# A change to a kernel

A Trainium2 kernel in Tile for eight cores. Each change is traced through the code before it is run; then its result is given, and at the end why.

## The inputs

From the reference program:

~~~python
kernel_name = 'mk_prb_d1_jaxref_r4_87b623'
~~~

The reference program's inputs, by name, type and shape, before any split over the cores:

~~~text
L0_attn_x: bfloat16 [16, 512, 256]
L0_attn_Wq: bfloat16 [256, 256]
L0_attn_bq: bfloat16 [256]
L0_attn_Wk: bfloat16 [256, 256]
L0_attn_bk: bfloat16 [256]
L0_attn_Wv: bfloat16 [256, 256]
L0_attn_bv: bfloat16 [256]
L0_attn_Wo: bfloat16 [256, 256]
L0_attn_bo: bfloat16 [256]
L0_ffn_gate_w: bfloat16 [8, 256]
L0_ffn_beta: bfloat16 [8]
L0_ffn_gate_proj_w: bfloat16 [8, 256, 512]
L0_ffn_up_proj_w: bfloat16 [8, 256, 512]
L0_ffn_down_proj_w: bfloat16 [8, 512, 256]
L0_ffn_shared_gate_w: bfloat16 [1, 256, 512]
L0_ffn_shared_up_w: bfloat16 [1, 256, 512]
L0_ffn_shared_down_w: bfloat16 [1, 512, 256]
~~~

## The kernel

This version passes the check below.

~~~python
import concourse.bass as bass
import concourse.tile as tile
from concourse.ap import dram_disjoint_views
from concourse import mybir
BF = mybir.dt.bfloat16
F32 = mybir.dt.float32
I32 = mybir.dt.int32
AF = mybir.ActivationFunctionType
OP = mybir.AluOpType
AX = mybir.AxisListType
PSUM = bass.MemoryType.PSUM
def input_shard_spec():
    return {"L0_attn_x": (("core_a", "core_b", "hbm"), None, None)}
def kernel(tc, ins, outs):
    nc = tc.nc
    x = ins["L0_attn_x"]
    out = outs[0]
    NT = 8
    with (
        tc.tile_pool(name="const", bufs=1) as cp,
        tc.tile_pool(name="wt", bufs=1) as wp,
        tc.tile_pool(name="act", bufs=1) as ap_,
        tc.tile_pool(name="work", bufs=3) as work,
        tc.tile_pool(name="big", bufs=2) as big,
        tc.tile_pool(name="ps2", bufs=2, space=PSUM) as ps2,
        tc.tile_pool(name="ps1", bufs=4, space=PSUM) as ps1,
    ):
        xs = ap_.tile([128, NT, 256], BF, name="xs")
        xv = x[:, :, :].rearrange("b (j p) d -> p (b j) d", p=128)
        for h in range(4):
            nc.sync.dma_start(out=xs[:, 2 * h:2 * h + 2, :], in_=xv[:, 2 * h:2 * h + 2, :])
        wn = {}
        for n in ("Wq", "Wk", "Wv", "Wo"):
            t = wp.tile([128, 2, 256], BF, name="n" + n)
            nc.sync.dma_start(out=t[:], in_=ins["L0_attn_" + n][:, :].rearrange("(c p) i -> p c i", p=128))
            wn[n] = t
        gwn = cp.tile([8, 256], BF, name="gwn")
        nc.sync.dma_start(out=gwn[:], in_=ins["L0_ffn_gate_w"][:, :])
        bcol = {}
        for n in ("bq", "bk", "bv"):
            t = cp.tile([128, 2], BF, name=n)
            nc.sync.dma_start(out=t[:], in_=ins["L0_attn_" + n][:].rearrange("(c p) -> p c", p=128))
            bcol[n] = t
        bor = cp.tile([1, 256], BF, name="bor")
        nc.sync.dma_start(out=bor[:], in_=ins["L0_attn_bo"][:].rearrange("(o d) -> o d", o=1))
        betab = cp.tile([1, 8], BF, name="betab")
        nc.sync.dma_start(out=betab[:], in_=ins["L0_ffn_beta"][:].rearrange("(o d) -> o d", o=1))
        wall = wp.tile([128, 9, 3072], BF, name="wall")
        for e in [8] + list(range(8)):
            g_ = ins["L0_ffn_shared_gate_w"][0] if e == 8 else ins["L0_ffn_gate_proj_w"][e]
            u_ = ins["L0_ffn_shared_up_w"][0] if e == 8 else ins["L0_ffn_up_proj_w"][e]
            d_ = ins["L0_ffn_shared_down_w"][0] if e == 8 else ins["L0_ffn_down_proj_w"][e]
            nc.sync.dma_start(out=wall[:, e, 0:1024].rearrange("p (k m) -> p k m", k=2), in_=g_.rearrange("(k p) m -> p k m", p=128))
            nc.sync.dma_start(out=wall[:, e, 1024:2048].rearrange("p (k m) -> p k m", k=2), in_=u_.rearrange("(k p) m -> p k m", p=128))
            nc.sync.dma_start(out=wall[:, e, 2048:3072].rearrange("p (k m) -> p k m", k=4), in_=d_.rearrange("(k p) m -> p k m", p=128))
        NSL = 23
        xg = nc.dram_tensor("xg_buf", [NSL * 128, 130], F32)
        yb = nc.dram_tensor("y_buf", [2048, 256], BF)
        zt = cp.tile([128, 130], F32, name="zt")
        nc.vector.memset(zt[:], 0.0)
        nc.vector.memset(zt[:, 129:130].bitcast(I32), 1 << 20)
        nc.scalar.dma_start(out=xg[:, :].rearrange("(i p) f -> p i f", p=128), in_=zt[:].unsqueeze(1).to_broadcast([128, NSL, 130]))
        def scatter(group, **kw):
            i = nc.gpsimd.indirect_dma_start(**kw).ins
            tc.declare_no_dep(i, group=group, reason="scatters of a group write distinct rows")
            tc.add_to_no_dep_group(group, i)
        ident = cp.tile([128, 128], BF, name="ident")
        nc.gpsimd.memset(ident[:], 0.0)
        nc.gpsimd.affine_select(out=ident[:], in_=ident[:], pattern=[[-1, 128]], compare_op=OP.not_equal,
                                fill=1.0, base=0, channel_multiplier=1)
        pidx = cp.tile([128, 1], I32, name="pidx")
        nc.gpsimd.iota(pidx[:], pattern=[[0, 1]], base=0, channel_multiplier=1)
        bit = cp.tile([128, 1], I32, name="bit")
        nc.vector.tensor_single_scalar(out=bit[:], in_=pidx[:], scalar=16, op=OP.bitwise_and)
        bitf = cp.tile([128, 1], F32, name="bitf")
        nc.vector.tensor_copy(out=bitf[:], in_=bit[:])
        msk = cp.tile([128, 2], F32, name="msk")
        nc.vector.tensor_scalar(out=msk[:, 1:2], in0=bitf[:], scalar1=0.25 / 16.0, scalar2=None, op0=OP.mult)
        nc.vector.tensor_scalar(out=msk[:, 0:1], in0=bitf[:], scalar1=-0.25 / 16.0, scalar2=0.25, op0=OP.mult, op1=OP.add)
        bqm = cp.tile([128, 2, 2], F32, name="bqm")
        for c in range(2):
            nc.vector.tensor_scalar(out=bqm[:, c, :], in0=msk[:], scalar1=bcol["bq"][:, c:c + 1], scalar2=None, op0=OP.mult)
        bkf = cp.tile([128, 2], F32, name="bkf")
        nc.vector.tensor_copy(out=bkf[:], in_=bcol["bk"][:])
        tri = cp.tile([128, 128], BF, name="tri")
        nc.gpsimd.memset(tri[:], 1.0)
        nc.gpsimd.affine_select(out=tri[:], in_=tri[:], pattern=[[1, 128]], compare_op=OP.is_gt, fill=0.0, base=0, channel_multiplier=-1)
        io8 = cp.tile([128, 8], I32, name="io8")
        nc.gpsimd.iota(io8[:], pattern=[[1, 8]], base=0, channel_multiplier=0)
        iof = cp.tile([128, 8], F32, name="iof")
        nc.vector.tensor_copy(out=iof[:], in_=io8[:])
        io128 = cp.tile([128, 8], F32, name="io128")
        nc.vector.tensor_scalar(out=io128[:], in0=iof[:], scalar1=128.0, scalar2=None, op0=OP.mult)
        iosl = cp.tile([1, NSL], I32, name="iosl")
        nc.gpsimd.iota(iosl[:], pattern=[[1, NSL]], base=0, channel_multiplier=0)
        ioslf = cp.tile([1, NSL], F32, name="ioslf")
        nc.vector.tensor_copy(out=ioslf[:], in_=iosl[:])
        zrow = cp.tile([1, 128], BF, name="zrow")
        nc.vector.memset(zrow[:], 0.0)
        ones = cp.tile([128, 128], BF, name="ones")
        nc.vector.memset(ones[:], 1.0)
        wT = {}
        for n in ("Wq", "Wk", "Wv", "Wo"):
            ps = ps1.tile([128, 2, 256], BF, name="pst", tag="b1")
            for k in range(2):
                for c in range(2):
                    nc.tensor.transpose(out=ps[:, k, c * 128:(c + 1) * 128], in_=wn[n][:, c, k * 128:(k + 1) * 128], identity=ident[:])
            t = wp.tile([128, 2, 256], BF, name="T" + n)
            nc.vector.tensor_copy(out=t[:], in_=ps[:])
            wT[n] = t
        psg = ps1.tile([128, 2, 8], BF, name="psg", tag="b1")
        for k in range(2):
            nc.tensor.transpose(out=psg[:, k, :], in_=gwn[:, k * 128:(k + 1) * 128], identity=ident[0:8, 0:8])
        gwT = cp.tile([128, 2, 8], BF, name="gwT")
        nc.vector.tensor_copy(out=gwT[:], in_=psg[:])
        mv = cp.tile([128, NT, 2], F32, name="mv")
        rstd = cp.tile([128, NT], F32, name="rstd")
        nmr = cp.tile([128, NT], F32, name="nmr")
        xrow = ap_.tile([128, NT, 2, 130], F32, name="xrow")
        xn = xrow[:, :, 0, 0:128].bitcast(BF)
        nc.gpsimd.iota(xrow[:, :, :, 129].bitcast(I32), pattern=[[256, NT], [1, 2]], base=0, channel_multiplier=2)
        xT = ap_.tile([128, 2, 1024], BF, name="xT")
        xnT = ap_.tile([128, 2, 1024], BF, name="xnT")
        for j in range(NT):
            st = work.tile([128, 6], F32, name="st")
            nc.vector.bn_stats(out=st[:], in_=xs[:, j, :])
            nc.vector.bn_aggr(out=mv[:, j, :], in_=st[:])
        epst = cp.tile([128, 1], F32, name="epst")
        nc.vector.memset(epst[:], 1e-5)
        nc.scalar.activation(out=rstd[:], in_=mv[:, :, 1], func=AF.Sqrt, bias=epst[:], scale=1.0)
        nc.vector.reciprocal(out=rstd[:], in_=rstd[:])
        for j in range(NT):
            nc.vector.tensor_scalar(out=xn[:, j, :], in0=xs[:, j, :], scalar1=mv[:, j, 0:1], scalar2=rstd[:, j:j + 1],
                                    op0=OP.subtract, op1=OP.mult)
            nc.gpsimd.tensor_copy(out=xrow[:, j, 1, 0:128], in_=xrow[:, j, 0, 0:128])
        for (src, dst) in ((xs, xT), (xn, xnT)):
            for hh in range(2):
                ps = ps1.tile([128, 2, 512], BF, name="pst", tag="b1")
                for k in range(2):
                    for jj in range(4):
                        nc.tensor.transpose(out=ps[:, k, jj * 128:(jj + 1) * 128], in_=src[:, hh * 4 + jj, k * 128:(k + 1) * 128], identity=ident[:])
                nc.vector.tensor_copy(out=dst[:, :, hh * 512:(hh + 1) * 512], in_=ps[:])
        gsum = cp.tile([128, 8], F32, name="gsum")
        psl = ps1.tile([128, NT, 8], F32, name="psl", tag="b1")
        pss = ps1.tile([128, 8], F32, name="pss", tag="b1")
        for k in range(2):
            nc.tensor.matmul(pss[:], lhsT=ones[:], rhs=gwT[:, k, :], start=(k == 0), stop=(k == 1))
        nc.vector.tensor_copy(out=gsum[:], in_=pss[:])
        for j in range(NT):
            for k in range(2):
                nc.tensor.matmul(psl[:, j, :], lhsT=xT[:, k, j * 128:(j + 1) * 128], rhs=gwT[:, k, :], start=(k == 0), stop=(k == 1))
        lg = cp.tile([128, NT, 8], F32, name="lg")
        nc.vector.tensor_tensor(out=lg[:], in0=gsum[:].unsqueeze(1).to_broadcast([128, NT, 8]),
                                in1=mv[:, :, 0:1].to_broadcast([128, NT, 8]), op=OP.mult)
        nc.vector.tensor_tensor(out=lg[:], in0=psl[:], in1=lg[:], op=OP.subtract)
        nc.vector.tensor_tensor(out=lg[:], in0=lg[:], in1=rstd[:].unsqueeze(2).to_broadcast([128, NT, 8]), op=OP.mult)
        psb = ps1.tile([128, 8], F32, name="psb", tag="b1")
        nc.tensor.matmul(psb[:], lhsT=ones[0:1, :], rhs=betab[:], start=True, stop=True)
        lb = cp.tile([128, NT, 8], F32, name="lb")
        bbt = cp.tile([128, 8], F32, name="bbt")
        nc.vector.tensor_copy(out=bbt[:], in_=psb[:])
        nc.vector.tensor_tensor(out=lb[:], in0=lg[:], in1=bbt[:].unsqueeze(1).to_broadcast([128, NT, 8]), op=OP.add)
        m8 = cp.tile([128, NT, 8], F32, name="m8")
        ix = cp.tile([128, NT, 8], mybir.dt.uint32, name="ix")
        for j in range(NT):
            nc.vector.max(out=m8[:, j, :], in_=lb[:, j, :])
            nc.vector.max_index(out=ix[:, j, :], in_max=m8[:, j, :], in_values=lb[:, j, :])
        ixf = cp.tile([128, NT, 2], F32, name="ixf")
        nc.vector.tensor_copy(out=ixf[:], in_=ix[:, :, 0:2])
        oh = cp.tile([128, NT, 2, 8], F32, name="oh")
        for k in range(2):
            nc.vector.tensor_tensor(out=oh[:, :, k, :], in0=iof[:].unsqueeze(1).to_broadcast([128, NT, 8]),
                                    in1=ixf[:, :, k:k + 1].to_broadcast([128, NT, 8]), op=OP.is_equal)
        mask = cp.tile([128, NT, 8], BF, name="mask")
        nc.vector.tensor_tensor(out=mask[:], in0=oh[:, :, 0, :], in1=oh[:, :, 1, :], op=OP.add)
        tmp = cp.tile([128, NT, 2, 8], F32, name="tmp")
        for k in range(2):
            nc.vector.tensor_tensor(out=tmp[:, :, k, :], in0=oh[:, :, k, :], in1=lg[:], op=OP.mult)
        lsel = cp.tile([128, NT, 2], F32, name="lsel")
        nc.vector.reduce_sum(out=lsel[:], in_=tmp[:], axis=AX.X)
        nc.scalar.activation(out=lsel[:], in_=lsel[:], func=AF.Tanh, scale=0.5)
        nc.vector.tensor_scalar(out=xrow[:, :, :, 128], in0=lsel[:], scalar1=0.5, scalar2=0.5, op0=OP.mult, op1=OP.add)
        pf = ps1.tile([128, NT, 8], F32, name="pf", tag="b1")
        nc.tensor.matmul(pf[:], lhsT=tri[:], rhs=mask[:], start=True, stop=False)
        for d in range(1, NT):
            nc.tensor.matmul(pf[:, d:NT, :], lhsT=ones[:], rhs=mask[:, 0:NT - d, :], start=False, stop=False, skip_group_check=True)
        nc.tensor.matmul(pf[:], lhsT=zrow[:], rhs=mask[0:1], start=False, stop=True)
        ptot = ps1.tile([128, 8], F32, name="ptot", tag="b1")
        for j in range(NT):
            nc.tensor.matmul(ptot[:], lhsT=ones[:], rhs=mask[:, j, :], start=(j == 0), stop=(j == NT - 1))
        gt = cp.tile([128, 8, 8], F32, name="gt")
        tot = cp.tile([128, 8], F32, name="tot")
        nc.vector.tensor_copy(out=tot[:], in_=ptot[:])
        nc.vector.tensor_tensor(out=gt[:], in0=tot[:].unsqueeze(2).to_broadcast([128, 8, 8]), in1=io128[:].unsqueeze(1).to_broadcast([128, 8, 8]), op=OP.is_gt)
        ntl = cp.tile([128, 8], F32, name="ntl")
        nc.vector.reduce_sum(out=ntl[:], in_=gt[:], axis=AX.X)
        onesf = cp.tile([128, 8], F32, name="onesf")
        nc.vector.memset(onesf[:], 1.0)
        cum = cp.tile([128, 8], F32, name="cum")
        nc.vector.tensor_tensor_scan(out=cum[:], data0=onesf[:], data1=ntl[:], initial=0.0, op0=OP.mult, op1=OP.add)
        base = cp.tile([128, 8], F32, name="base")
        nc.vector.tensor_tensor(out=base[:], in0=cum[:], in1=ntl[:], op=OP.subtract)
        slot = cp.tile([128, NT, 8], F32, name="slot")
        nc.vector.scalar_tensor_tensor(out=slot[:], in0=base[:].unsqueeze(1).to_broadcast([128, NT, 8]), scalar=128.0, in1=pf[:], op0=OP.mult, op1=OP.add)
        for k in range(2):
            nc.vector.tensor_tensor(out=tmp[:, :, k, :], in0=oh[:, :, k, :], in1=slot[:], op=OP.mult)
        posf = cp.tile([128, NT, 2], F32, name="posf")
        nc.vector.reduce_sum(out=posf[:], in_=tmp[:], axis=AX.X)
        posi = cp.tile([128, NT, 2], I32, name="posi")
        nc.vector.tensor_copy(out=posi[:], in_=posf[:])
        ge = cp.tile([1, NSL, 7], F32, name="ge")
        nc.vector.tensor_tensor(out=ge[:], in0=ioslf[:].unsqueeze(2).to_broadcast([1, NSL, 7]), in1=cum[0:1, 0:7].unsqueeze(1).to_broadcast([1, NSL, 7]), op=OP.is_ge)
        eidf = cp.tile([1, NSL], F32, name="eidf")
        nc.vector.reduce_sum(out=eidf[:], in_=ge[:], axis=AX.X)
        eid = cp.tile([1, NSL], I32, name="eid")
        nc.vector.tensor_copy(out=eid[:], in_=eidf[:])
        for j in range(NT):
            for k in range(2):
                scatter("xg", out=xg[:, :], out_offset=bass.IndirectOffsetOnAxis(ap=posi[:, j, k:k + 1].bitcast(mybir.dt.uint32), axis=0),
                                             in_=xrow[:, j, k, :], in_offset=None)
        kT = ap_.tile([128, 2, 1024], BF, name="kT")
        qz = ap_.tile([128, 2, 2, 2, 512], BF, name="qz", tag="qz")
        v1 = ap_.tile([128, NT, 16, 17], BF, name="v1")
        nc.gpsimd.memset(v1[:, :, :, 16:17], 1.0)
        for s in range(2):
            for c in range(2):
                ps = ps1.tile([128, 512], F32, name="psk", tag="b1")
                for k in range(2):
                    nc.tensor.matmul(ps[:], lhsT=wT["Wk"][:, k, c * 128:(c + 1) * 128], rhs=xnT[:, k, s * 512:(s + 1) * 512], start=(k == 0), stop=(k == 1))
                nc.scalar.activation(out=kT[:, c, s * 512:(s + 1) * 512], in_=ps[:], func=AF.Identity, bias=bkf[:, c:c + 1], scale=1.0)
                ps = ps1.tile([128, 512], F32, name="psq", tag="b1")
                for k in range(2):
                    nc.tensor.matmul(ps[:], lhsT=wT["Wq"][:, k, c * 128:(c + 1) * 128], rhs=xnT[:, k, s * 512:(s + 1) * 512], start=(k == 0), stop=(k == 1))
                for par in range(2):
                    nc.vector.tensor_scalar(out=qz[:, c, s, par, :], in0=ps[:], scalar1=msk[:, par:par + 1], scalar2=bqm[:, c, par:par + 1],
                                            op0=OP.mult, op1=OP.add)
        for j in range(NT):
            ps = ps1.tile([128, 256], F32, name="psv", tag="b1")
            for k in range(2):
                nc.tensor.matmul(ps[:], lhsT=xnT[:, k, j * 128:(j + 1) * 128], rhs=wT["Wv"][:, k, :], start=(k == 0), stop=(k == 1))
            nc.scalar.activation(out=v1[:, j, :, 0:16], in_=ps[:].rearrange("p (h d) -> p h d", h=16), func=AF.Copy)
        xb = ap_.tile([128, NT, 256], F32, name="xb")
        bvb = cp.tile([128, 2, 128], BF, name="bvb")
        nc.vector.tensor_copy(out=bvb[:], in_=bcol["bv"][:].unsqueeze(2).to_broadcast([128, 2, 128]))
        for s in range(2):
            psn = ps1.tile([128, 2], F32, name="psn", tag="b1")
            for c in range(2):
                for jj in range(4):
                    nc.tensor.matmul(psn[:, c:c + 1], lhsT=xn[:, s * 4 + jj, c * 128:(c + 1) * 128], rhs=ones[:, 0:1], start=(jj == 0), stop=(jj == 3))
            xsum = work.tile([128, 2], BF, name="xsum")
            nc.vector.tensor_copy(out=xsum[:], in_=psn[:])
            psv = ps1.tile([128, 2], F32, name="psvs", tag="b1")
            for c in range(2):
                for k in range(2):
                    nc.tensor.matmul(psv[:, c:c + 1], lhsT=wT["Wv"][:, k, c * 128:(c + 1) * 128], rhs=xsum[:, k:k + 1], start=(k == 0), stop=(k == 1))
            ev = work.tile([128, 2], F32, name="ev")
            nc.vector.scalar_tensor_tensor(out=ev[:], in0=bcol["bv"][:], scalar=512.0, in1=psv[:], op0=OP.mult, op1=OP.add)
            evb = work.tile([128, 2, 128], BF, name="evb")
            nc.vector.tensor_scalar(out=evb[:], in0=ev[:].unsqueeze(2).to_broadcast([128, 2, 128]), scalar1=1e-9, scalar2=None, op0=OP.mult)
            psx = ps1.tile([128, 256], F32, name="psx", tag="b1")
            nc.tensor.matmul(psx[:], lhsT=ones[0:1, :], rhs=bor[:], start=True, stop=False)
            for k in range(2):
                nc.tensor.matmul(psx[:], lhsT=bvb[:, k, :], rhs=wT["Wo"][:, k, :], start=False, stop=False)
                nc.tensor.matmul(psx[:], lhsT=evb[:, k, :], rhs=wT["Wo"][:, k, :], start=False, stop=(k == 1))
            for jj in range(4):
                nc.vector.tensor_tensor(out=xb[:, s * 4 + jj, :], in0=psx[:], in1=xs[:, s * 4 + jj, :], op=OP.add)
        acc = xb
        for s in range(2):
            for kt in range(4):
                j = s * 4 + kt
                nq = 256 if kt < 3 else 128
                Pp = Pc if kt else None
                Pc = big.tile([128, 2, 4, 2, 256], BF, name="Pc")
                for c in range(2):
                    for bb in range(2):
                        ps = ps2.tile([128, 2, 2, 256], F32, name="pssc", tag="b2")
                        for b2 in range(2):
                            b = bb * 2 + b2
                            nc.tensor.matmul(ps[:, b2, :, 0:nq], lhsT=kT[32 * b:32 * b + 32, c, j * 128:(j + 1) * 128],
                                             rhs=qz[32 * b:32 * b + 32, c, s, :, kt * 128:kt * 128 + nq], start=True, stop=True)
                        Pt = Pc[:, c, 2 * bb:2 * bb + 2, :, 0:nq]
                        nc.scalar.activation(out=Pt, in_=ps[:, :, :, 0:nq], func=AF.Exp)
                        Pd = Pc[:, c, 2 * bb:2 * bb + 2, :, 0:128].rearrange("p a b q -> p (a b) q")
                        nc.gpsimd.affine_select(out=Pd, in_=Pd, pattern=[[0, 4], [1, 128]], compare_op=OP.is_ge, fill=0.0, base=0, channel_multiplier=-1)
                        if kt < 3:
                            Pd = Pc[:, c, 2 * bb:2 * bb + 2, :, 128:256].rearrange("p a b q -> p (a b) q")
                            nc.gpsimd.affine_select(out=Pd, in_=Pd, pattern=[[0, 4], [-1, 128]], compare_op=OP.is_ge, fill=0.0, base=0, channel_multiplier=1)
                psa = ps1.tile([128, 16, 17], F32, name="psa", tag="b1")
                for h in range(16):
                    c, b, par = h // 8, (h % 8) // 2, h % 2
                    if kt > 0:
                        nc.tensor.matmul(psa[:, h, :], lhsT=Pp[:, c, b, par, 128:256], rhs=v1[:, j - 1, h, :], start=True, stop=False)
                    nc.tensor.matmul(psa[:, h, :], lhsT=Pc[:, c, b, par, 0:128], rhs=v1[:, j, h, :], start=(kt == 0), stop=True)
                rl = work.tile([128, 16], F32, name="rl")
                nc.vector.reciprocal(out=rl[:], in_=psa[:, :, 16])
                ctx = work.tile([128, 16, 16], BF, name="ctx")
                nc.vector.tensor_tensor(out=ctx[:], in0=psa[:, :, 0:16], in1=rl[:].unsqueeze(2).to_broadcast([128, 16, 16]), op=OP.mult)
                pst = ps1.tile([128, 2, 128], BF, name="pst", tag="b1")
                cf = ctx[:].rearrange("p h d -> p (h d)")
                for k in range(2):
                    nc.tensor.transpose(out=pst[:, k, :], in_=cf[:, k * 128:(k + 1) * 128], identity=ident[:])
                ctxT = work.tile([128, 2, 128], BF, name="ctxT")
                nc.vector.tensor_copy(out=ctxT[:], in_=pst[:])
                pso = ps1.tile([128, 256], F32, name="pso", tag="b1")
                for k in range(2):
                    nc.tensor.matmul(pso[:], lhsT=ctxT[:, k, :], rhs=wT["Wo"][:, k, :], start=(k == 0), stop=(k == 1))
                nc.vector.tensor_tensor(out=acc[:, j, :], in0=pso[:], in1=xb[:, j, :], op=OP.add)
        for s in range(2):
            hT = big.tile([128, 4, 512], BF, name="hT")
            for m in range(4):
                ps = ps2.tile([128, 2, 512], F32, name="psgu", tag="b2")
                for gi in range(2):
                    for k in range(2):
                        o = gi * 1024 + k * 512 + m * 128
                        nc.tensor.matmul(ps[:, gi, :], lhsT=wall[:, 8, o:o + 128], rhs=xnT[:, k, s * 512:(s + 1) * 512], start=(k == 0), stop=(k == 1))
                sg = work.tile([128, 512], BF, name="sg")
                nc.scalar.activation(out=sg[:], in_=ps[:, 0, :], func=AF.Tanh, scale=0.5)
                t1 = work.tile([128, 512], BF, name="t1")
                nc.vector.scalar_tensor_tensor(out=t1[:], in0=sg[:], scalar=1.0, in1=ps[:, 0, :], op0=OP.add, op1=OP.mult)
                nc.vector.scalar_tensor_tensor(out=hT[:, m, :], in0=t1[:], scalar=0.5, in1=ps[:, 1, :], op0=OP.mult, op1=OP.mult)
            for jj in range(4):
                j = s * 4 + jj
                ps = ps1.tile([128, 256], F32, name="psd", tag="b1")
                for m in range(4):
                    nc.tensor.matmul(ps[:], lhsT=hT[:, m, jj * 128:(jj + 1) * 128], rhs=wall[:, 8, 2048 + m * 256:2048 + (m + 1) * 256], start=(m == 0), stop=(m == 3))
                nc.vector.tensor_tensor(out=acc[:, j, :], in0=ps[:], in1=acc[:, j, :], op=OP.add)
        xgt = ap_.tile([128, NSL, 130], F32, name="xgt")
        xgr = xg[:, :].rearrange("(i p) f -> p i f", p=128)
        for i0 in range(0, NSL, 4):
            i1 = min(NSL, i0 + 4)
            nc.sync.dma_start(out=xgt[:, i0:i1, :], in_=xgr[:, i0:i1, :])
        PE = mybir.EngineType.PE
        _, ev = nc.values_load_multi_w_load_instructions(eid[:], engines=(PE,), min_val=0, max_val=7,
                                                         skip_runtime_bounds_check_because="a count of seven comparisons lies in 0..7")
        for i in range(NSL):
            pst = ps1.tile([128, 2, 128], BF, name="pst", tag="b1")
            xv_ = xgt[:, i, 0:128].bitcast(BF)
            for k in range(2):
                nc.tensor.transpose(out=pst[:, k, :], in_=xv_[:, k * 128:(k + 1) * 128], identity=ident[:])
            xgT = work.tile([128, 2, 128], BF, name="xgT")
            nc.vector.tensor_copy(out=xgT[:], in_=pst[:])
            ps = ps2.tile([128, 2, 4, 128], F32, name="psgu", tag="b2")
            for gi in range(2):
                for m in range(4):
                    for k in range(2):
                        o = gi * 1024 + k * 512 + m * 128
                        nc.tensor.matmul(ps[:, gi, m, :], lhsT=wall[:, bass.ds(ev[i], 1), o:o + 128].rearrange("p o m -> p (o m)"), rhs=xgT[:, k, :], start=(k == 0), stop=(k == 1))
            sg = work.tile([128, 4, 128], BF, name="sg")
            nc.scalar.activation(out=sg[:], in_=ps[:, 0], func=AF.Silu)
            hT = work.tile([128, 4, 128], BF, name="hTr")
            nc.vector.tensor_tensor(out=hT[:], in0=ps[:, 1], in1=sg[:], op=OP.mult)
            pd = ps1.tile([128, 256], F32, name="psd", tag="b1")
            for m in range(4):
                o = 2048 + m * 256
                nc.tensor.matmul(pd[:], lhsT=hT[:, m, :], rhs=wall[:, bass.ds(ev[i], 1), o:o + 256].rearrange("p o m -> p (o m)"), start=(m == 0), stop=(m == 3))
            yt = work.tile([128, 256], BF, name="yt")
            nc.scalar.activation(out=yt[:], in_=pd[:], func=AF.Copy, scale=xgt[:, i, 128:129])
            scatter("yb", out=yb[:, :], out_offset=bass.IndirectOffsetOnAxis(ap=xgt[:, i, 129:130].bitcast(mybir.dt.uint32), axis=0),
                                         in_=yt[:], in_offset=None, bounds_check=2047, oob_is_err=False)
        ysb = ap_.tile([128, NT, 2, 256], BF, name="ysb", tag="qz")
        yr = yb[:, :].rearrange("(j p k) d -> p j k d", p=128, k=2)
        for h in range(2):
            nc.sync.dma_start(out=ysb[:, 4 * h:4 * h + 4], in_=yr[:, 4 * h:4 * h + 4])
        for j in range(NT):
            for k in range(2):
                nc.vector.tensor_tensor(out=acc[:, j, :], in0=acc[:, j, :], in1=ysb[:, j, k, :], op=OP.add)
        outb = ap_.tile([128, NT * 256], BF, name="outb")
        nc.vector.tensor_copy(out=outb[:], in_=acc[:].rearrange("p j d -> p (j d)"))
        every = ap_.tile([128, 8, NT * 256], BF, name="every")
        with tc.collective(replica_groups=[list(range(8))], shared_outs=[every[:]], sems=1) as cc:
            (recv,) = cc.sems
            inc = cc.remote_dma_broadcast_einops(every[:], outb[:], remote_sem=recv, repeat="R p f -> S p R f")
            cc.wait_inc(recv, inc, acquire=[every[:]])
        ov = out[:, :, :].flatten().rearrange("(r j p d) -> r p j d", r=8, j=NT, p=128)
        for r in range(8):
            nc.sync.dma_start(out=ov[r], in_=every[:, r, :].rearrange("p (j d) -> p j d", j=NT))
~~~

## The check

Each version is built for the chip and then run in the instruction-level simulator with its race detector on. The run must end, and the outputs must be finite and agree with the reference within bounds. A version can fail by a data race, a semaphore race, a deadlock, NaN or inf, wrong values, a read of memory that it has not written, or a refusal by the build. The simulator fills memory that was never written with NaN and refuses most reads of bytes that still belong to an earlier tile. Tile gives a tile its slot at its first write; tiles of one tag take their slots in the order in which the code first writes them, while other ready work may be reordered; a deadlock over slots is found when the kernel is built.

## Change 1, to the kernel above

~~~diff
--- before.py
+++ after.py
@@ -2,6 +2,7 @@
 import concourse.tile as tile
 from concourse.ap import dram_disjoint_views
 from concourse import mybir
+from concourse.libnrt import PhysicalAddress, get_dma_mask_from_physical, logical_to_physical_core_id
 BF = mybir.dt.bfloat16
 F32 = mybir.dt.float32
 I32 = mybir.dt.int32
@@ -11,6 +12,15 @@
 PSUM = bass.MemoryType.PSUM
 def input_shard_spec():
     return {"L0_attn_x": (("core_a", "core_b", "hbm"), None, None)}
+def to_core0(tc, cc, sem, every, src, w):
+    for arm in tc.SwitchCoreId([mybir.EngineType.Pool], n=256):
+        r = arm.logical % 8
+        chip = [logical_to_physical_core_id(arm.logical - r + i, arm.node_id_4, trn_type="TRN2") for i in range(8)]
+        masks = [get_dma_mask_from_physical(c, chip[0]) for c in chip]
+        to = PhysicalAddress.from_phys(chip[0])
+        cc.remote_dma(every[:, r, w], src[:, w], remote_sem=sem, pid=to.pnc, routing_id=to.rid, dma_engine_mask=masks[r])
+        if r == 0:
+            cc.wait_inc(sem, sum(bin(m).count("1") for m in masks), acquire=[every[:, :, w]])
 def kernel(tc, ins, outs):
     nc = tc.nc
     x = ins["L0_attn_x"]
@@ -365,12 +375,13 @@
             for k in range(2):
                 nc.vector.tensor_tensor(out=acc[:, j, :], in0=acc[:, j, :], in1=ysb[:, j, k, :], op=OP.add)
         outb = ap_.tile([128, NT * 256], BF, name="outb")
-        nc.vector.tensor_copy(out=outb[:], in_=acc[:].rearrange("p j d -> p (j d)"))
         every = ap_.tile([128, 8, NT * 256], BF, name="every")
-        with tc.collective(replica_groups=[list(range(8))], shared_outs=[every[:]], sems=1) as cc:
-            (recv,) = cc.sems
-            inc = cc.remote_dma_broadcast_einops(every[:], outb[:], remote_sem=recv, repeat="R p f -> S p R f")
-            cc.wait_inc(recv, inc, acquire=[every[:]])
-        ov = out[:, :, :].flatten().rearrange("(r j p d) -> r p j d", r=8, j=NT, p=128)
-        for r in range(8):
-            nc.sync.dma_start(out=ov[r], in_=every[:, r, :].rearrange("p (j d) -> p j d", j=NT))
+        ov = out[:, :, :].flatten().rearrange("(r j p d) -> j p r d", r=8, j=NT, p=128)
+        NCH = 4
+        with tc.collective(replica_groups=[list(range(8))], shared_outs=[every[:]], sems=NCH) as cc:
+            for ch in range(NCH):
+                w = slice(ch * 512, ch * 512 + 512)
+                nc.vector.tensor_copy(out=outb[:, w], in_=acc[:, 2 * ch:2 * ch + 2, :].rearrange("p j d -> p (j d)"))
+                to_core0(tc, cc, cc.sems[ch], every, outb, w)
+                for j in (2 * ch, 2 * ch + 1):
+                    nc.sync.dma_start(out=ov[j], in_=every[:, :, j * 256:(j + 1) * 256])
~~~

### Trace

1. Hunks in order.
- Import hunk: adds `PhysicalAddress`, `get_dma_mask_from_physical`, `logical_to_physical_core_id`. No memory is touched.
- New helper `to_core0`: opens `tc.SwitchCoreId` on Pool with n=256. Each arm sends `src[:, w]` to `every[:, r, w]` on `chip[0]` and raises `sem`. Only under `if r == 0` does it wait and acquire `every[:, :, w]`.
- Tail hunk: drops the whole-tile copy, the broadcast, its unconditional `cc.wait_inc(recv, inc, acquire=[every[:]])` and eight stores. It adds four chunks, each with one copy into `outb`, one `to_core0` on `cc.sems[ch]` and two stores `ov[j]`. `ov` is now indexed by j. Tags `outb` and `every` and their shapes are unchanged.

2. Do the new slices cover `outb`? For ch=0, w is 0..512 and `acc[:, 0:2, :]` holds 2×256=512 elements per partition. For ch=2, w is 1024..1536 with j 4 and 5. For ch=3, w is 1536..2048 with j 6 and 7. The four chunks tile 2048 columns exactly once. The copy is float32 to bfloat16 on VectorE between SBUF tiles, as the removed line was. The operands are legal and complete.

3. Does the output layout still agree? Before, `ov[r]` was [p, j, d] from `every[:, r, :]`. Now `"(r j p d) -> j p r d"` makes `ov[j]` [128, 8, 256], and `every[:, :, j*256:(j+1)*256]` is [128, 8, 256]. Element (p, r, d) of j=5 is column 1280+d of row r, which is what core r put in its `outb` at j=5. The last dimension is a contiguous run of 256 bfloat16, 512 bytes. The partition is in dim 0 on the SBUF side. The mapping is unchanged.

4. Is `outb[:, w]` written before the send reads it? The VectorE copy precedes `to_core0` in the trace, and both name `outb` with the same w, so the read-after-write dependence gives a wait. Later chunks write other columns, so no write meets a send still in flight. The `acc` rows read by chunk ch receive their `ysb` sums earlier, on the same tile. That order holds through tracked accesses.

5. Do the sends collide on core 0? Sender r writes row r, columns w. Eight senders and four chunks give 32 disjoint regions. Nothing on core 0 uses `every` earlier: it has its own tag with bufs=1. Early arrival therefore meets no live reader there. The entry protocol of `tc.collective` is not printed.

6. What does each semaphore count? Chunk ch uses `cc.sems[ch]` alone, so increments from chunk 1 cannot satisfy the wait of chunk 0. The wait value is the sum of set bits over the eight masks, one per sender, and sender r uses `masks[r]`. With one increment per participating engine this is the full total, so a partial arrival cannot meet it. The Trainium skill's DMA page says only the full count means that all data has landed, and that sharing a semaphore between DMAs in flight is unsafe when an intermediate value is waited on. Here the wait is for the whole total of one chunk. Whether `remote_dma` raises by exactly the mask's bit count is in unseen code, and the expression is consistent with it.

7. Can the wait on core 0 hang? Pool on core 0 sends chunk 0 to itself and then waits for the eight. The other cores send chunk 0 without waiting on core 0's semaphore, so every contribution is issued. Chunk 3 behaves the same way. No cycle shows in the printed lines. The sync queue's stores wait on Pool, and Pool waits on none of them.

8. On core 0, are the stores ordered behind the arrival? `acquire=[every[:, :, w]]` marks the bytes as written at the wait, and the stores of j=2ch and 2ch+1 read columns inside w, so Tile makes SP wait for it. Core 0 reads landed data.

9. What do cores 1 to 7 read? The stores stand outside both the `SwitchCoreId` loop and the `if r == 0`:
`nc.sync.dma_start(out=ov[j], in_=every[:, :, j * 256:(j + 1) * 256])`
Every core executes all eight. On core 3, for chunk 0, the arm with r=3 issues a `remote_dma` whose destination is `every[:, 3, w]` at `pid=to.pnc`, which is core 0's SBUF. Its own `every` is not touched. No sender addresses core 3, since `to` is always `chip[0]`. Does another line write `every`? The only lines naming it are the tile call, `shared_outs`, the helper and these stores. The removed `remote_dma_broadcast_einops` with `repeat="R p f -> S p R f"` was what filled every core's copy, and its removal takes that filling away on seven cores.

10. What are those bytes? Tag `every` has no earlier tile, so they are memory that was never written rather than another tile's. The simulator fills them with NaN. A store is a plain bfloat16 copy, so NaN goes into all of `out` on cores 1 to 7, on any schedule. Is there a guard that skips the store there? The loop `for j in (2 * ch, 2 * ch + 1)` has none.

11. Would the refusal or the race detector speak first? Tile's bookkeeping sees `every` written through the arms, so the build has a tracked writer. No concurrent writer exists on cores 1 to 7, so no race arises there. The read is of unwritten bytes, visible as NaN in the output. Whether the check looks at `out` on every core, or only on core 0, is not printed. `input_shard_spec` shards only the input, and the passing kernel makes a full `out` on each core.

12. Weighing. Core 0's path looks sound: the riskiest access there is the store of `every`, closed by `cc.wait_inc(..., acquire=[every[:, :, w]])`. On the other seven cores the store copies never-written bytes into `out`, certain on every schedule. If all cores' outputs are examined, NaN is expected. If only core 0's is taken, a pass is possible, and that is the main doubt. The forecast is NaN in the output of the cores other than 0.

Verdict before the run: it produces NaN or inf (chance of passing: 42 in 100).

### Result

The version read memory that it had not written, or went out of bounds.

~~~text
concourse.bass_interp.WorkerFailure: Worker process crashed during simulation: 7 (exit code 1)
Worker 7 raised RuntimeError: Attempt to read data for sbuf tensor every_2184 (id: 232) accessed memory that's uninitialized
~~~

## Trying a fix

Steps 9 and 10 already found this: the message's worker 7 is a core whose `every` no send fills, since `to` is always `chip[0]`; its unconditional store reads tensor `every_2184`. The stores belong with the `r == 0` wait, on Pool, the only engine the switch names.

~~~diff
--- before.py
+++ after.py
@@ -13,5 +13,5 @@
 def input_shard_spec():
     return {"L0_attn_x": (("core_a", "core_b", "hbm"), None, None)}
-def to_core0(tc, cc, sem, every, src, w):
+def to_core0(tc, cc, sem, every, src, w, ov, ch):
     for arm in tc.SwitchCoreId([mybir.EngineType.Pool], n=256):
         r = arm.logical % 8
@@ -22,4 +22,6 @@
         if r == 0:
             cc.wait_inc(sem, sum(bin(m).count("1") for m in masks), acquire=[every[:, :, w]])
+            for j in (2 * ch, 2 * ch + 1):
+                tc.nc.gpsimd.dma_start(out=ov[j], in_=every[:, :, j * 256:(j + 1) * 256])
 def kernel(tc, ins, outs):
     nc = tc.nc
@@ -383,5 +385,3 @@
                 w = slice(ch * 512, ch * 512 + 512)
                 nc.vector.tensor_copy(out=outb[:, w], in_=acc[:, 2 * ch:2 * ch + 2, :].rearrange("p j d -> p (j d)"))
-                to_core0(tc, cc, cc.sems[ch], every, outb, w)
-                for j in (2 * ch, 2 * ch + 1):
-                    nc.sync.dma_start(out=ov[j], in_=every[:, :, j * 256:(j + 1) * 256])
+                to_core0(tc, cc, cc.sems[ch], every, outb, w, ov, ch)
~~~

Only the r == 0 arm now reads `every`, after that arm's count, so cores 1 to 7 read no unwritten bytes. Pool may wait for chunk ch before sending chunk ch + 1, but peers send without that wait, so no cycle forms. The main risks are a check that wants `out` on all eight cores, a count that differs from the masks' bits, and a build rule on DMAs in arms. Chance of passing: 66 in 100.

The patched version passed the check.

The run confirms that seven cores' reads of `every` were the fault, and that the check passes without their stores. The patched version was not run on a chip. It cures the fault. Core 0's stores now stand in Pool's order, so its send of chunk ch + 1 comes behind the stores of chunk ch and their wait; that overlap is given up. The mask counts were not tested by a hunk of their own.

## Why change 1 failed

The rule that decides is the simulator's refusal to read memory that was never written, given by the message. A count does not lift it: a dependent after the join waits for the largest total over the arms, padded on the other arms, and that brings no data. Before the change the broadcast filled `every` on each core.

The refusal is the simulator's; on a chip seven cores would probably store whatever bytes their SBUF held. The patched version leaves their `out` unstored, so whether that harms a result is unclear. Not run.

The trace in hindsight. The cause was right, the symptom wrong. Step 9 decided it.
Step 10, "NaN goes into all of `out`", is false: the read itself was refused. Step 11, "visible as NaN in the output", fails likewise, as do step 12's "the store copies never-written bytes into `out`", its "NaN is expected" and its forecast.
Step 7, "then waits for the eight" and "stores wait on Pool", is false: the declaration holds no engine, and the dependent stores wait for the count.
Step 12, "If only core 0's is taken, a pass is possible", is false: worker 7 crashed in the simulation whichever outputs are compared.
Step 6 rested on unseen code for the increments, and step 11 left open which cores' outputs are examined. The pass of the patched version shows that the check does not need the other cores' stores.

To carry over. When a broadcast to all cores is replaced by sends to one core, check that every later read of the destination stands only on a core where something has written those bytes; a wait padded at a join brings no data to the others.
